# A change to a kernel

A Trainium2 kernel in raw Bass. Each change is traced through the code before it is run; then its result is given, and at the end why.

## The inputs

From the reference program:

~~~python
kernel_name = 'mk_prb_d2_jaxref_r8_2739e7'
~~~

The reference program's inputs, by name, type and shape:

~~~text
L0_attn_hidden_states: float32 [4, 512, 256]
L0_attn_w_qkv: float32 [768, 256]
L0_attn_b_qkv: float32 [768]
L0_attn_w_out: float32 [256, 256]
L0_attn_b_out: float32 [256]
L0_ffn_gate_weight: float32 [16, 256]
L0_ffn_w_gate: float32 [16, 256, 176]
L0_ffn_w_up: float32 [16, 256, 176]
L0_ffn_w_down: float32 [16, 176, 256]
L0_ffn_ws_gate: float32 [256, 352]
L0_ffn_ws_up: float32 [256, 352]
L0_ffn_ws_down: float32 [352, 256]
L1_attn_w_qkv: float32 [384, 256]
L1_attn_b_qkv: float32 [384]
L1_attn_w_out: float32 [256, 256]
L1_attn_b_out: float32 [256]
L1_ffn_W1: float32 [7, 256, 256]
L1_ffn_Wg: float32 [7, 256, 256]
L1_ffn_W2: float32 [7, 256, 256]
L1_ffn_Ws1: float32 [256, 256]
L1_ffn_Wsg: float32 [256, 256]
L1_ffn_Ws2: float32 [256, 256]
L1_ffn_gate_w: float32 [256, 7]
L1_ffn_gate_b: float32 [7]
L1_ffn_biases: float32 [7]
~~~

## The kernel

This version passes the check below. Parts that the changes do not touch are left out, as marked.

~~~python
import concourse.bass as bass
from concourse import mybir
from contextlib import ExitStack
P = 128
B, S, H = 4, 512, 256
T = B * S
TT = T // P
KH = H // P
QT = S // P
E0, TOP0, F0, FS0 = 16, 4, 176, 352
E1, TOP1, F1 = 7, 3, 256
NE, TOP, F = (E0, E1), (TOP0, TOP1), (F0, F1)
NPAIR = tuple(-(-(T * k // P + e - 1) // 2) for e, k in zip(NE, TOP))
PAD = 4 * P
ROWS = tuple(-(-2 * n * P // PAD) * PAD for n in NPAIR)
# ... lines 16 to 21 left out
NCH1 = (E1 + 1) * KH
NFS0, NFS1 = 3, F1 // P
# ... lines 24 to 33 left out
def program(nc, x_in, aw0_in, aw1_in, ws0_in, moe0_in, moe1_in, pad_in, const_in, bias_in, out):
# ... lines 35 to 37 left out
    with ctx:
# ... lines 39 to 41 left out
        def sem(name):
            return ctx.enter_context(nc.semaphore(name))
# ... lines 44 to 63 left out
        xt_hi = [place(f"xt_hi{l}", c, [P, KH, T], f32r) for l, c in enumerate((xt0, xt1))]
        xt_lo = [place(f"xt_lo{l}", c + 4096, [P, KH, T], f32r) for l, c in enumerate((xt0, xt1))]
        xn = [place(f"xn{l}", c, [P, TT, HX]) for l, c in enumerate((xn0, xn1))]
# ... lines 67 to 70 left out
        def areas(l, cols):
            e, k = NE[l], TOP[l]
            shapes = {"r8": [TT, 8], "m8": [TT, 8], "i8": [TT, 8], "fi": [TT, k], "oh": [TT, k, e], "mask": [TT, e],
                      "tmp": [TT, k, e], "scan0": [25, e], "scan1": [25, e], "base": [TT, e], "cmpb": [2 * NPAIR[l] * e]}
# ... lines 75 to 83 left out
        w_shared = [[place(f"wsh0_{f}", work0 + 2 * WD * f, [P, 2, WD], f32r) for f in range(NFS0)],
                    [place(f"wsh1_{f}", c, [P, 2, WD], f32r) for f, c in enumerate((xt1 + 8192, on1 + 4104))]]
# ... lines 86 to 91 left out
        xb = [place(f"xb{l}", a, [P, 2, 2, HX]) for l, (a, c) in enumerate(two)]
        xbh = [place(f"xbh{l}", a + 1032, [P, 2, 2 * KH, P], f32r) for l, (a, c) in enumerate(two)]
        xbl = [place(f"xbl{l}", a + 2056, [P, 2, 2 * KH, P], f32r) for l, (a, c) in enumerate(two)]
        sgb = [place(f"sgb{l}", a, [P, 2, F1]) for l, a in enumerate(hidden)]
        hb = [place(f"hb{l}", a + 512, [P, 2, F1]) for l, a in enumerate(hidden)]
        hbh = [place(f"hbh{l}", c, [P, 2, 2 * KH, P], f32r) for l, (a, c) in enumerate(two)]
        hbl = [place(f"hbl{l}", c + 1024, [P, 2, 2 * KH, P], f32r) for l, (a, c) in enumerate(two)]
        yb = [place(f"yb{l}", c + 2048, [P, 2, 2, H]) for l, (a, c) in enumerate(two)]
        yg = [[place(f"yg{l}_{b}", c, [P, TOP[l], QT, H]) for b, c in enumerate(at)] for l, at in
              enumerate(((xt1, xt1 + 8192, on1, M + 15872), [M + TOP[1] * QT * H * b for b in range(B)]))]
        shared = (work0 + 4608, M + 12288)
        hs_hi = [place(f"hs_hi{l}", c, [P, 4, S], f32r) for l, c in enumerate(shared)]
        hs_lo = [place(f"hs_lo{l}", c + 2048, [P, 4, S], f32r) for l, c in enumerate(shared)]
        sgs = [place(f"sgs{l}", c + 4096, [P, 2, S]) for l, c in enumerate(shared)]
        hhs = [place(f"hhs{l}", c + 5120, [P, 2, S]) for l, c in enumerate(shared)]
        psum = ctx.enter_context(nc.psum_tensor("psum", [P, 8, 512], f32))
# ... lines 108 to 110 left out
        before, ones = const[:, CF0:CF0 + P], const[:, CF0 + P:CF0 + 2 * P]
# ... lines 112 to 145 left out
        qk_hi, qk_lo = tr(4, S), tr(4, S)
        v_hi, v_lo = tr(QT, H), tr(QT, H)
        p_hi, p_lo = tr(QT, S), tr(QT, S)
        c_hi, c_lo = tr(KH, S), tr(KH, S)
        vt = tf(KH, S)
        prob = tf(QT, S)
# ... lines 152 to 154 left out
        qc, kc = tr(KH, 3, S), tr(3, S)
        qs = [tr(S) for _ in range(2)]
        km = [tr(R, S) for _ in range(4)]
        mz = tr(QT, P)
        qm_both = place("qm", on1 + 4104, [P, 2, S], f32r)
        qm = [qm_both[:, n, :] for n in range(2)]
        kv = tf(S)
        va = tf(QT, NG * 32)
        pt = [tf(R, S), tf(R, S), place("pt2", M + 32848, [P, R, S])]
        ot = tf(S)
        mx = tf(2, QT * R)
        rec = place("rec", SM + 2560, [P, QT * R, 2])
        lt = [place("lt0", rt0 + 5088, [P, B, S]), work_f1[:, 1536:1536 + T].rearrange("p (b t) -> p b t", b=B)]
        s_x, s_c = [sem(f"s_xin{b}") for b in range(B)], sem("s_c")
        s_lt, s_lx, s_zero, s_nm = (sem(n) for n in ("s_lt", "s_lx", "s_zero", "s_nm"))
        s_raw, s_split, s_wh = sem("s_raw"), sem("s_split"), sem("s_wh")
        s_dve, s_xb, s_ve, s_rt = sem("s_dve"), sem("s_xb"), sem("s_ve"), sem("s_rt")
        s_xn, s_xnT, s_xh, s_xl = sem("s_xn"), sem("s_xnT"), sem("s_xh"), sem("s_xl")
        s_lg, s_ex, s_exd, s_lc = sem("s_lg"), sem("s_ex"), sem("s_exd"), sem("s_lc")
        a_pj, a_hi, a_lo, a_vt, a_vx = sem("a_pj"), sem("a_hi"), sem("a_lo"), sem("a_vt"), sem("a_vx")
        a_vh, a_vl, a_sc, a_m, a_n = sem("a_vh"), sem("a_vl"), sem("a_sc"), sem("a_m"), sem("a_n")
# ... lines 176 to 182 stand in the diff
        w_raw, w_hi, w_pool, w_dve = [sem(f"w_raw{i}") for i in range(3)], sem("w_hi"), sem("w_pool"), sem("w_dve")
        m_raw, m_whi, m_wlo, m_ps = [sem(f"m_raw{i}") for i in range(4)], sem("m_whi"), sem("m_wlo"), sem("m_ps")
        m_xb, m_st = ([sem(f"{n}{i}") for i in range(2)] for n in ("m_xb", "m_st"))
        m_ix, m_tx, m_xh, m_xl = (sem(n) for n in ("m_ix", "m_tx", "m_xh", "m_xl"))
        m_u, m_sg, m_h, m_pad = sem("m_u"), sem("m_sg"), sem("m_h"), sem("m_pad")
        m_th, m_hh, m_hl, m_d, m_y = (sem(n) for n in ("m_th", "m_hh", "m_hl", "m_d", "m_y"))
        m_yg, m_fin = [sem(f"m_yg{b}") for b in range(B)], sem("m_fin")
        def pairs(l, n):
            return n + l * NPAIR[0]
        def pairs_by_two(l, step, n):
            return step * (n + l * (NPAIR[0] // 2))
        def blocks_of(l, j):
            return 1 if l == 0 and j == NPAIR[0] - 1 else 2
        def landed(l, i, n):
            before_it = NPAIR[0] // 2 if l else 0
            short = i == (NPAIR[0] - 1) % 2 and n + before_it >= NPAIR[0] // 2
            return 32 * (n + before_it) - (16 if short else 0)
        def tiles(l, n):
            return n + l * B * NFS0
        def batches(l, n):
            return n + l * B
        def layers(l, n):
            return n + l
        def scattered(l, n):
            return n + l * 16 * TT * TOP0
        def choices(l, n):
            return 2 * (n + l * TOP0)
        def sums(l, b):
            return b if l == 0 else B - 1 + b
        b_pj, b_kv, b_hi, b_lo, b_vt, b_va = (sem(n) for n in ("b_pj", "b_kv", "b_hi", "b_lo", "b_vt", "b_va"))
        b_qd, b_kd, b_sn, b_mx = (sem(n) for n in ("b_qd", "b_kd", "b_sn", "b_mx"))
        b_m1, b_m2, b_mt, b_qm, b_st, b_ex = (sem(n) for n in ("b_m1", "b_m2", "b_mt", "b_qm", "b_st", "b_ex"))
        b_km = sem("b_km")
        b_pv, b_ot, b_ox, b_rc, b_on, b_nt = (sem(n) for n in ("b_pv", "b_ot", "b_ox", "b_rc", "b_on", "b_nt"))
        b_nh, b_nl, b_o, b_y = (sem(n) for n in ("b_nh", "b_nl", "b_o", "b_y"))
# ... lines 218 to 230 left out
                return w[:, 0:WD], w[:, WD:2 * WD]
            return w_shared[1][n - E1 * KH][:, 0, :], w_shared[1][n - E1 * KH][:, 1, :]
        def expert0(e):
            return wexp[0][:, e * WE0:(e + 1) * WE0]
        def xt_bank(layer, b, k):
            return ((0, 2), (3, 0), (6, 7), (4, 5))[b][k] if layer == 1 else 2 * b + k
        def routes(b, s):
            return isinstance(b, int) and b == 0 and s == NG
        def turns(s, following):
            never = QT * R
            return {"maxima": 2, "outputs": 11, "values": 12 if s == NG + 1 else never,
                    "project": 13 if following and NG - 3 <= s < NG else never}
        ring, read = {}, []
        def next_bank(engine, use, reader, value):
            if len(read) >= 3:
                engine.wait_ge(*read[-3])
            ring[use] = psum[:, (len(read) + 1) % 3, :]
            read.append((reader, value))
# ... lines 249 to 254 stand in the diff
                sp.dma_start(x[:, b * QT:(b + 1) * QT, :],
                             x_in[b * S:(b + 1) * S, :].rearrange("(p t) h -> p t h", t=QT)).then_inc(s_x[b], 16)
            sp.dma_start(const[:], const_in).then_inc(s_c, 16)
            sp.dma_start(bias[:], bias_in).then_inc(s_c, 16)
            sp.dma_start(raw0[:], aw0_in).then_inc(s_raw, 16)
            sp.dma_start(ws_raw[:], ws0_in.rearrange("(f p) c -> p f c", p=P)).then_inc(m_ws, 16)
            sp.wait_ge(s_split, SPLIT_A0)
            for l in range(2):
                n = ROWS[l] // PAD
                sp.dma_start(xg[l].rearrange("(n p) h -> n p h", p=PAD),
                             pad_in[l * PAD:(l + 1) * PAD, :].unsqueeze(0).broadcast_to([n, PAD, HX])).then_inc(m_init, 16)
            def load_expert(e):
                if e >= 3:
                    low_ready(sp, e - 3)
                sp.dma_start(stage0[:, e % 3, :], moe0_in[e * P:(e + 1) * P, :]).then_inc(w_raw[e % 3], 16)
            def load_first_pairs(l):
                for j in range(2):
                    sp.dma_start(xb[l][:, j], pair_rows(l, j)).then_inc(m_xb[j], 16)
            def load_results(l, b, k):
                r = k * T + b * S
                sp.dma_start(yg[l][b][:, k], yk[l][r:r + S, :].rearrange("(p t) h -> p t h", t=QT)).then_inc(m_yg[b], 16)
            for e in range(9):
                load_expert(e)
            sp.wait_ge(m_scat, scattered(0, 16 * TT * TOP0))
# ... lines 279 to 281 left out
            low_ready(sp, 13)
            low_ready(sp, E0 - 1)
            sp.wait_ge(m_tx, 11)
            sp.dma_start(raw1[0][:], aw1_in[:, 0:AWA]).then_inc(s_raw, 16)
            sp.dma_start(raw1[1][:], aw1_in[:, AWA:AW1]).then_inc(s_raw, 16)
            sp.wait_ge(s_split, SPLIT_A1)
            for i in range(2):
                sp.wait_ge(m_st[i], landed(0, i, NPAIR[0] // 2))
# ... lines 290 to 292 left out
            def stack_keys(u):
                b, g = u // NG, u % NG
                if g == 0:
                    sp.wait_ge(b_lo, 3 * b + (2 if b else 1))
                if u:
                    sp.wait_ge(b_kd, u * R * 16)
                if u < 4:
                    sp.wait_ge(b_km, u + 3)
                else:
                    sp.wait_ge(b_st, 2 * QT * (u - 3))
                for r in range(R):
                    sp.dma_start(km[u % 4][24 * r:24 * r + 24, r, :].bitcast(f32),
                                 kc[g * HD:(g + 1) * HD].bitcast(f32)).then_inc(b_kd, 16)
            def stack_queries(u):
                b, g = u // NG, u % NG
                if g % 4 == 0:
                    sp.wait_ge(b_lo, 3 * b + (3 if g else 1 if b else 2))
                if u:
                    sp.wait_ge(b_qd, u * 16)
                if u >= 2:
                    sp.wait_ge(b_qm, u - 1)
                else:
                    sp.wait_ge(b_km, u + 1)
                sp.dma_start(qs[u % 2][0:24 * R, :].bitcast(f32),
                             qc[g % 4 * 32:g % 4 * 32 + 32, g // 4].bitcast(f32)).then_inc(b_qd, 16)
            for u in range(B * NG):
                stack_keys(u)
                stack_queries(u)
            def load_weights(n):
                if n >= 4:
                    sp.wait_ge(m_wlo, n - 3)
                sp.dma_start(stage1[:, n % 4, :], moe1_in[n * P:(n + 1) * P, :]).then_inc(m_raw[n % 4], 16)
            for n in range(4):
                load_weights(n)
            sp.wait_ge(m_scat, scattered(1, 16 * TT * TOP1))
            sp.wait_ge(b_nt, 2 * B)
            load_first_pairs(1)
            for n in range(4, NCH1):
                load_weights(n)
            for i in range(2):
                sp.wait_ge(m_st[i], landed(1, i, len(range(i, NPAIR[1], 2))))
# ... lines 334 to 345 stand in the diff
            nc.gpsimd.memset(zero[:, 1:2], -0.5).then_inc(s_zero, 1)
            pool.wait_ge(s_zero, 2)
            def high(o, i):
                return nc.gpsimd.tensor_tensor(o, i, zero[:, 0:1].broadcast_to([P, i.shape[1]]), ALU.add)
            def root(layer, b):
                pool.wait_ge(s_ve, layer * B + b + 1)
                nc.gpsimd.tensor_tensor(rs[:, 2, b * QT:(b + 1) * QT], rs[:, 0, b * QT:(b + 1) * QT],
                                        zero[:, 1:2].broadcast_to([P, QT]), ALU.pow).then_inc(s_rt, 1)
            for b in range(B):
                root(0, b)
            def add_bias(layer, t):
                nc.gpsimd.tensor_tensor(x[:, t, :], x[:, t, :], bo[layer], ALU.add).then_inc(s_xb, 1)
            def dispatch(l, n):
                k, t = n // TT, n % TT
                if n == 0:
                    pool.wait_ge(m_slot, layers(l, 1))
                    pool.wait_ge(m_init, 2 * 16)
                    pool.wait_ge(s_xn, (l + 1) * TT)
                if t == 0:
# ... lines 365 to 368 left out
                    nc.gpsimd.tensor_tensor(column(0), token, choice[:, k:k + 1].broadcast_to([P, TT]), ALU.add).then_inc(m_dc, 1)
# ... lines 370 to 374 left out
            def results(l, j):
                pool.wait_ge(m_ix, pairs(l, j + 1))
                pool.wait_ge(m_y, pairs(l, j + 1))
# ... lines 378 to 380 left out
            def low_down(e):
                w, r = expert0(e), stage0[:, e % 3, :]
                pool.wait_ge(w_hi, e + 1)
                down = slice(WR0 - H, WR0)
# ... lines 385 to 392 left out
            def add_results(b):
                pool.wait_ge(m_yg[b], 16 * (TOP0 + TOP1))
                nc.gpsimd.tensor_tensor(yg[1][b][:, 1], yg[1][b][:, 1], yg[1][b][:, 2], ALU.add).then_inc(m_ps, 1)
# ... lines 396 to 402 left out
            for n in range(TT * TOP0):
# ... lines 404 to 411 left out
            for j in range(NPAIR[0]):
# ... lines 413 to 419 left out
                if j == 18:
                    for i, c in enumerate((slice(0, AWA), slice(AWA, AW1))):
# ... lines 422 to 426 left out
            for b in range(B):
                for g in range(NG):
                    pool.wait_ge(b_mt, b * NG + g + 1)
                    u = b * NG + g - 12
                    if 0 <= u < TT:
                        for i in range(TOP1):
                            dispatch(1, u * TOP1 + i)
            for j in range(NPAIR[1]):
# ... lines 435 to 442 left out
        def _(pe):
# ... lines 444 to 454 left out
            def logits(layer, b, o):
                gate_hi, gate_lo = (w0_hi[2], w0_lo[2]) if layer == 0 else (w1_hi[2], w1_lo[2])
                tok = slice(b * S, (b + 1) * S)
# ... lines 458 to 467 left out
            def to_tokens(bank, y_hi, y_lo, w_hi, w_lo, first, last):
                for t in range(QT):
                    tok = slice(t * P, (t + 1) * P)
# ... lines 471 to 478 left out
            def shared_up(l, j, nf):
                k, f = j // nf, j % nf
                if j >= 2:
                    pe.wait_ge(f_h, tiles(l, j - 1))
                tok = slice(k * S, (k + 1) * S)
                for c in range(2):
                    for i in range(KH):
                        col = slice((c * KH + i) * P, (c * KH + i + 1) * P)
                        ins = mm3(psum[:, 2 * c + j % 2, :], w_shared[l][f][:, 0, col], w_shared[l][f][:, 1, col],
                                  xt_hi[l][:, i, tok], xt_lo[l][:, i, tok], i == 0, i == KH - 1)
                ins.then_inc(f_gu, 1)
            def shared_down(l, j, nf):
                k, f = j // nf, j % nf
                pe.wait_ge(f_lo, tiles(l, j + 1))
                if k >= 1 and f == 0:
                    pe.wait_ge(f_y, batches(l, k))
                to_tokens(6, hs_hi[l][:, j % 4, :], hs_lo[l][:, j % 4, :], w_shared[l][f][:, 0, WC:WD], w_shared[l][f][:, 1, WC:WD],
                          f == 0, f == nf - 1).then_inc(f_dn, 1)
            def pair_t(l, j):
                pe.wait_ge(m_xb[j % 2], pairs_by_two(l, 16, j // 2 + 1))
                if j >= 1:
                    pe.wait_ge(m_xl, pairs(l, j))
# ... lines 501 to 505 left out
            def pair_up(l, j, off):
                width = 2 * F[l]
                pe.wait_ge(m_xl, pairs(l, j + 1))
                if j >= 2:
                    pe.wait_ge(m_h, pairs(l, j - 1))
# ... lines 511 to 519 left out
            def hidden_t(l, j):
                pe.wait_ge(m_h, pairs(l, j + 1))
                if j >= 1:
                    pe.wait_ge(m_hl, pairs(l, j))
# ... lines 524 to 528 left out
            def pair_down(l, j, off):
                pe.wait_ge(m_hl, pairs(l, j + 1))
                if j >= 2:
                    pe.wait_ge(m_y, pairs(l, j - 1))
# ... lines 533 to 535 left out
                    hi, lo = ([q[l][:, j % 2, i * KH + c, :] for c in range(KH)] for q in (hbh, hbl))
                    if l == 0:
                        w = [wexp[0][:, bass.ds(off[i] + a, H)] for a in (WR0 - 2 * H, WE0 - H, WR0 - H)]
                        nc.tensor.matmul(o, hi[0], w[0], start=i == 0, stop=False)
                        nc.tensor.matmul(o, hi[0], w[1], start=False, stop=False)
                        nc.tensor.matmul(o, lo[0], w[0], start=False, stop=False)
                        nc.tensor.matmul(o, hi[1], w[2], start=False, stop=False)
                        ins = nc.tensor.matmul(o, lo[1], w[2], start=False, stop=i == last)
                    else:
                        for c in range(KH):
                            w = [wexp[1][:, bass.ds(off[i] + ((2 * c + q) * WD + 2 * F1), H)] for q in range(2)]
                            nc.tensor.matmul(o, hi[c], w[0], start=i == 0 and c == 0, stop=False)
                            nc.tensor.matmul(o, hi[c], w[1], start=False, stop=False)
                            ins = nc.tensor.matmul(o, lo[c], w[0], start=False, stop=i == last and c == KH - 1)
                ins.then_inc(m_d, 1)
            def experts_ready(l, j):
                for e in (2 * j, 2 * j + 1):
                    if e < NE[l]:
                        if l == 0:
# ... lines 555 to 561 stand in the diff
                        banks_free(4)
                        pair_t(l, 0)
                    if j + 1 < NPAIR[l]:
                        pair_t(l, j + 1)
                    if j < NPAIR[l]:
                        offs[j] = [pe.value_load(eid[0:1, 2 * j + i:2 * j + i + 1], min_val=0,
                                                 max_val=(NE[l] - 1) * (WE0, WE1)[l]) for i in range(blocks_of(l, j))]
                        experts_ready(l, j)
                        if j < 2:
                            banks_free(2 * j)
                        pair_up(l, j, offs[j])
                    if 0 <= j - 1 < NPAIR[l]:
                        hidden_t(l, j - 1)
# ... lines 575 to 580 stand in the diff
                tokens_t(0, b)
            def project0(n0, n1, b1, o0):
                for n in range(n0, n1):
                    for i in range(KH):
                        ins = mm3(psum[:, o0 + n - n0, :], w0_hi[0][:, i, n * P:(n + 1) * P], w0_lo[0][:, i, n * P:(n + 1) * P],
                                  xt_hi[0][:, i, bass.ts(b1, S)], xt_lo[0][:, i, bass.ts(b1, S)], i == 0, i == KH - 1)
                    ins.then_inc(a_pj, 1)
            def values_by_key0(b1):
                for t in range(QT):
                    for c in range(KH):
                        ins = nc.tensor.transpose(psum[:, 6 + t // 2, (t % 2) * H + c * P:(t % 2) * H + (c + 1) * P],
                                                  vt[:, c, t * P:(t + 1) * P], ident)
                    if t % 2:
                        ins.then_inc(a_vx, 1)
            def attention0(b, last):
                pe.wait_ge(a_lo, b * 4 + 4)
                for t in range(QT):
                    if t == 2:
                        pe.wait_ge(a_y, b + 1)
                    for i in range(KH):
                        q = slice(t * P, (t + 1) * P)
# ... lines 602 to 636 left out
            shared_up(0, 0, NFS0)
            shared_up(0, 1, NFS0)
            pe.wait_ge(s_lc, 1)
            for j in range(B * NFS0):
                if j + 2 < B * NFS0:
                    shared_up(0, j + 2, NFS0)
# ... lines 643 to 649 left out
            pe.wait_ge(f_y, batches(0, B))
# ... lines 651 to 659 left out
            routed(0, after_attention0)
            pe.wait_ge(m_y, pairs(0, NPAIR[0]))
            NP, NQ = NG * QT * R, NG * QT
            def project(n, b1, o):
                for i in range(KH):
                    ins = mm3(o, w1_hi[0][:, i, n * P:(n + 1) * P], w1_lo[0][:, i, n * P:(n + 1) * P],
                              xt_hi[1][:, i, bass.ts(b1, S)], xt_lo[1][:, i, bass.ts(b1, S)], i == 0, i == KH - 1)
# ... lines 667 to 753 left out
            def sum_results(b, bank):
                pe.wait_ge(m_yg[b], 16 * TOP0)
                for c in range(2):
                    for k in range(1, TOP0):
                        ins = nc.tensor.matmul(psum[:, bank + c, :], ident, yg[0][b][:, k, 2 * c:2 * c + 2, :],
                                               start=(k == 1), stop=(k == TOP0 - 1))
                ins.then_inc(m_ps, 1)
# ... lines 761 to 793 left out
                    ins.then_inc(b_nt, 1)
            pe.wait_ge(b_on, B * NG // 2)
            attention_t(0)
            attention_t(1)
            pe.wait_ge(b_ot, B * NG // 2)
            for t in range(QT):
                ins = nc.tensor.transpose(psum[:, 7, t * P:(t + 1) * P], ot[:, t * P:(t + 1) * P], ident)
            ins.then_inc(b_ox, 1)
            attention_t(2)
            for b in range(B):
                if b == 1:
                    pe.wait_ge(b_on, B * NG // 2 + 1)
                    attention_t(B - 1)
                tok = slice(b * S, (b + 1) * S)
                pe.wait_ge(b_nl, 2 * b + 2)
                for i in range(KH):
                    ins = to_tokens(2 * b, on_hi[:, i, tok], on_lo[:, i, tok], w1_hi[1][:, i, :], w1_lo[1][:, i, :],
                                    i == 0, i == KH - 1)
# ... lines 812 to 821 stand in the diff
                if j + 2 < B * NFS1:
                    shared_up(1, j + 2, NFS1)
                shared_down(1, j, NFS1)
        @block.scalar
        def _(act):
            def copy(o, i):
                return nc.scalar.copy(o, i)
            def high_parts(layer, b):
                for k in range(KH):
                    act.wait_ge(s_xnT, layer * 2 * B + b * KH + k + 1)
                    copy(xt_hi[layer][:, k, b * S:(b + 1) * S], psum[:, xt_bank(layer, b, k), :]).then_inc(s_xh, 1)
            def normalised(layer, b):
                act.wait_ge(s_nm, layer * B + b + 1)
                for t in range(b * QT, (b + 1) * QT):
                    nc.scalar.activation(xn[layer][:, t, 0:H], x[:, t, :], ACT.Identity, scale=rs[:, 4, t:t + 1],
                                         bias=rs[:, 7, t:t + 1]).then_inc(s_xn, 1)
            def logits(layer, b, o):
                act.wait_ge(s_lg, layer * B + b + 1)
                copy(lt[layer][:, b, :], o).then_inc(s_lt, 1)
# ... lines 841 to 854 left out
            def pair_high(l, j):
                act.wait_ge(m_tx, pairs(l, j + 1))
                if j >= 2:
                    act.wait_ge(m_u, pairs(l, j - 1))
                n = blocks_of(l, j) * H
                copy(xbh[l][:, j % 2].rearrange("p c t -> p (c t)")[:, 0:n], psum[:, 4, 0:n]).then_inc(m_xh, 1)
            def pair_silu(l, j):
                act.wait_ge(m_u, pairs(l, j + 1))
                if j >= 1:
                    act.wait_ge(m_h, pairs(l, j))
# ... lines 865 to 867 left out
            def hidden_high(l, j):
                act.wait_ge(m_th, pairs(l, j + 1))
                if j >= 2:
                    act.wait_ge(m_d, pairs(l, j - 1))
                n = blocks_of(l, j) * H
                copy(hbh[l][:, j % 2].rearrange("p c t -> p (c t)")[:, 0:n], psum[:, 5, 0:n]).then_inc(m_hh, 1)
            def pair_out(l, j):
                act.wait_ge(m_d, pairs(l, j + 1))
                if j >= 2:
                    act.wait_ge(m_st[j % 2], landed(l, j % 2, j // 2))
                act.wait_ge(m_ix, pairs(l, j + 1))
# ... lines 879 to 882 left out
            def load_pair(l, j):
                act.wait_ge(m_ix, pairs(l, j - 1))
                act.dma_start(xb[l][:, j % 2, 0:blocks_of(l, j)], pair_rows(l, j)).then_inc(m_xb[j % 2], 16)
            def routed(l, weights):
                pair_high(l, 0)
                load_pair(l, 2)
                for j in range(NPAIR[l] + 2):
                    if j + 1 < NPAIR[l]:
                        pair_high(l, j + 1)
                        if j + 3 < NPAIR[l]:
                            load_pair(l, j + 3)
                    if j < NPAIR[l]:
                        pair_silu(l, j)
                    if 0 <= j - 1 < NPAIR[l]:
                        hidden_high(l, j - 1)
                    if j >= 2:
                        pair_out(l, j - 2)
                    weights(j)
# ... lines 901 to 962 left out
            act.wait_ge(m_scat, scattered(0, 16 * TT * TOP0))
            def more_experts(j):
                for e in {0: (9, 10), 1: (11,), 2: (12,), 3: (13,), 4: (14,), 5: (15,)}.get(j, ()):
                    high_expert(e)
                if j == 20:
                    act.wait_ge(s_raw, 3 * 16)
                    for i, c in enumerate((slice(0, AWA), slice(AWA, AW1))):
                        copy(awr[1][:, c], raw1[i][:]).then_inc(s_wh, 1)
            routed(0, more_experts)
            act.wait_ge(s_split, SPLIT_A1)
            for i in range(2):
                act.wait_ge(m_st[i], landed(0, i, NPAIR[0] // 2))
            for b in range(B):
                for k in (2, 3):
                    r = k * T + b * S
                    act.dma_start(yg[0][b][:, k], yk[0][r:r + S, :].rearrange("(p t) h -> p t h", t=QT)).then_inc(m_yg[b], 16)
            for n in range(2):
                copy(qs[n], zero[:, 0:1].broadcast_to([P, S])).then_inc(b_km, 1)
            for n in range(4):
                copy(km[n], max_rows.unsqueeze(2).broadcast_to([P, R, S])).then_inc(b_km, 1)
# ... lines 983 to 1044 left out
            def weights_high(n):
                act.wait_ge(m_raw[n % 4], 16 * (n // 4 + 1))
                if n >= 10:
                    act.wait_ge(b_o, B)
                if n < E1 * KH:
                    o = wexp[1][:, n * 2 * WD:n * 2 * WD + WD]
                else:
                    o = w_shared[1][n - E1 * KH][:, 0, :]
                copy(o, stage1[:, n % 4, :]).then_inc(m_whi, 1)
            act.wait_ge(m_scat, scattered(1, 16 * TT * TOP1))
            for n in range(2 * B):
                act.wait_ge(b_nt, n + 1)
                b, k = n // KH, n % KH
                copy(on_hi[:, k, b * S:(b + 1) * S], psum[:, n, :]).then_inc(b_nh, 1)
            for n in range(10):
                weights_high(n)
            def more_weights(j):
                for n in (2 * j + 10, 2 * j + 11):
                    if n < NCH1:
# ... lines 1064 to 1069 stand in the diff
            done = [0]
            def then(ins):
                done[0] += 1
                ins.then_inc(s_dve, 1)
                dve.wait_ge(s_dve, done[0])
            def moments(layer, b):
                for t in range(b * QT, (b + 1) * QT):
                    ins = v.bn_stats(st[:, t, :], x[:, t, :])
                then(ins)
                for t in range(b * QT, (b + 1) * QT):
                    ins = v.bn_aggr(mv[:, t, :], st[:, t, :])
                then(ins)
                tiles = slice(b * QT, (b + 1) * QT)
                v.tensor_scalar(rs[:, 0, tiles], mv[:, tiles, 1], EPS, None, ALU.add).then_inc(s_ve, 1)
            def root(layer, b):
                tiles = slice(b * QT, (b + 1) * QT)
                ve, r0, t1, rstd = (rs[:, i, tiles] for i in (0, 2, 3, 4))
                dve.wait_ge(s_rt, layer * B + b + 1)
                then(v.tensor_tensor(t1, r0, r0, ALU.mult))
                then(v.tensor_tensor(t1, t1, ve, ALU.mult))
                then(v.tensor_scalar(t1, t1, -0.5, 1.5, ALU.mult, ALU.add))
# ... lines 1091 to 1093 left out
            def low_parts(layer, b):
                for k in range(KH):
                    dve.wait_ge(s_xh, layer * 2 * B + b * KH + k + 1)
                    tok = slice(b * S, (b + 1) * S)
                    v.tensor_tensor(xt_lo[layer][:, k, tok], psum[:, xt_bank(layer, b, k), :], xt_hi[layer][:, k, tok].bitcast(f32),
                                    ALU.subtract).then_inc(s_xl, 1)
            def take_logits(layer, ne):
# ... lines 1101 to 1104 left out
                else:
                    v.tensor_tensor(lg[:, :, 0:ne], logits, gate_b.unsqueeze(1).broadcast_to([P, TT, ne]),
                                    ALU.add).then_inc(s_lc, 1)
                dve.wait_ge(s_lc, layer + 1)
            def add_to_tokens(tiles, bank):
                return v.tensor_tensor(x[:, tiles, :], x[:, tiles, :],
                                       psum[:, bank:bank + 2, :].rearrange("p c (t h) -> p (c t) h", h=H), ALU.add)
# ... lines 1112 to 1122 left out
            def mask_steps(l):
                e, k, q = NE[l], TOP[l], rt[l]
                p, r8, m8, i8, fi, oh, mask = pr[:, :, 0:e], q["r8"], q["m8"], q["i8"], q["fi"], q["oh"], q["mask"]
                if l == 1:
                    note(v.memset(r8[:], -3.0e38))
                    yield
                dve.wait_ge(s_exd, l + 1)
                note(v.reduce_sum(sm1, p, AX.X))
                yield
                noted()
                note(v.reciprocal(mx1, sm1))
                yield
                noted()
                note(v.tensor_tensor(p, p, mx1.unsqueeze(2).broadcast_to([P, TT, e]), ALU.mult))
                yield
                noted()
                if l == 1:
                    note(v.tensor_tensor(r8[:, :, 0:e], p, route_b.unsqueeze(1).broadcast_to([P, TT, e]), ALU.add))
                    yield
                    noted()
                ranked = lg if l == 0 else r8
                for t in range(TT):
                    note(v.max(m8[:, t, :], ranked[:, t, :]))
                    yield
                    noted()
                    note(v.max_index(i8[:, t, :], m8[:, t, :], ranked[:, t, :]))
                    yield
                noted()
                note(v.tensor_copy(fi[:], i8[:, :, 0:k]))
                yield
# ... lines 1153 to 1156 left out
                yield
                noted()
                v.reduce_sum(mask[:], oh[:].rearrange("p t k e -> p t e k"), AX.X).then_inc(m_mask, 1)
                yield
# ... lines 1161 to 1169 left out
            def slot_steps(l):
                e, k, q, nb = NE[l], TOP[l], rt[l], 2 * NPAIR[l]
# ... lines 1172 to 1174 left out
                yield
                noted()
                for n, d in enumerate((1, 2, 4, 8)):
                    a, c = scan[n % 2], scan[(n + 1) % 2]
                    note(v.tensor_tensor(c[:, 8:25, :], a[:, 8:25, :], a[:, 8 - d:25 - d, :], ALU.add))
                    yield
# ... lines 1181 to 1184 left out
                yield
                noted()
                note(v.reduce_sum(nblk, cb, AX.X))
                yield
# ... lines 1189 to 1192 left out
                yield
                noted()
                note(v.reduce_sum(first_block, ce, AX.X))
                yield
                noted()
                note(v.tensor_tensor(base[:], base[:], scan[0][:, 8:24, :], ALU.add))
                yield
                noted()
                note(v.scalar_tensor_tensor(out=base[:], in0=first_block.unsqueeze(1).broadcast_to([P, TT, e]),
                                            scalar=float(P), in1=base[:], op0=ALU.mult, op1=ALU.add))
                yield
                noted()
                note(v.tensor_tensor(tmp[:], oh[:], base[:].unsqueeze(2).broadcast_to([P, TT, k, e]), ALU.mult))
                yield
                noted()
                note(v.reduce_sum(fi[:], tmp[:], AX.X))
                yield
                noted()
                note(v.tensor_copy(slot[l][:], fi[:].rearrange("p t k -> p (t k)")))
                yield
                note(v.tensor_tensor(tmp[:], oh[:], p.unsqueeze(2).broadcast_to([P, TT, k, e]), ALU.mult))
                yield
# ... lines 1215 to 1217 left out
                yield
                noted()
                if l == 1:
                    note(v.reduce_sum(mx1, weight, AX.X))
                    yield
                    noted()
                    note(v.reciprocal(sm1, mx1))
                    yield
                    noted()
                    note(v.tensor_tensor(weight, weight, sm1.unsqueeze(2).broadcast_to([P, TT, k]), ALU.mult))
                    yield
                    noted()
                at = q["cmpb"][0:1, :].rearrange("p (b e) -> p b e", e=e)
                note(v.tensor_tensor(at, blocks[0:1, 0:nb].unsqueeze(2).broadcast_to([1, nb, e]),
                                     first_block[0:1].unsqueeze(1).broadcast_to([1, nb, e]), ALU.is_ge))
                yield
                noted()
                note(v.reduce_sum(small[0:1, 0:nb], at, AX.X))
                yield
                noted()
                v.tensor_scalar(eid[0:1, 0:nb], small[0:1, 0:nb], -1.0, float((WE0, WE1)[l]),
                                ALU.add, ALU.mult).then_inc(m_slot, 1)
                dve.wait_ge(m_slot, layers(l, 1))
                yield
            def shared(l, nf, between):
# ... lines 1243 to 1249 stand in the diff
                    if j % nf == 0 and j:
                        add_shared(j // nf - 1)
                    between(j, 0)
                    dve.wait_ge(f_hi, tiles(l, j + 1))
                    v.tensor_tensor(hs_lo[l][:, j % 4, :], hhs[l][:, j % 2, :], hs_hi[l][:, j % 4, :].bitcast(f32),
                                    ALU.subtract).then_inc(f_lo, 1)
                    between(j, 1)
                add_shared(B - 1)
            def pair_index(l, j):
                dve.wait_ge(m_xb[j % 2], pairs_by_two(l, 16, j // 2 + 1))
                if j >= 8:
                    dve.wait_ge(m_st[j % 2], landed(l, j % 2, j // 2 - 3))
                nb = blocks_of(l, j)
                v.tensor_copy(dest[:, j % 8, 0:nb], xb[l][:, j % 2, 0:nb, H:H + 1].rearrange("p n o -> p (n o)"))
                v.tensor_copy(share[:, j % 8, 0:nb], xb[l][:, j % 2, 0:nb, H + 1:HX].rearrange("p n o -> p (n o)")).then_inc(m_ix, 1)
            def pair_low(l, j):
                dve.wait_ge(m_xh, pairs(l, j + 1))
                n = blocks_of(l, j) * H
                v.tensor_tensor(xbl[l][:, j % 2].rearrange("p c t -> p (c t)")[:, 0:n], psum[:, 4, 0:n],
                                xbh[l][:, j % 2].rearrange("p c t -> p (c t)")[:, 0:n].bitcast(f32), ALU.subtract).then_inc(m_xl, 1)
            def pair_hidden(l, j):
                dve.wait_ge(m_sg, pairs(l, j + 1))
                if j >= 1:
                    dve.wait_ge(m_th, pairs(l, j))
# ... lines 1274 to 1277 left out
                v.tensor_tensor(hb[l][:, 0:nb, 0:F[l]], sgb[l][:, 0:nb, 0:F[l]], g[:, :, F[l]:2 * F[l]], ALU.mult).then_inc(m_h, 1)
            def hidden_low(l, j):
                dve.wait_ge(m_hh, pairs(l, j + 1))
# ... lines 1281 to 1283 left out
            def routed(l, weights):
                pair_index(l, 0)
                pair_low(l, 0)
                for j in range(NPAIR[l] + 1):
                    if j + 1 < NPAIR[l]:
                        pair_index(l, j + 1)
                        pair_low(l, j + 1)
                    if j < NPAIR[l]:
                        pair_hidden(l, j)
                    if j >= 1:
                        hidden_low(l, j - 1)
                    weights(j)
            def combine0(b, bank):
                dve.wait_ge(f_y, batches(0, b + 1))
                dve.wait_ge(s_xb, TT)
                dve.wait_ge(m_yg[b], 16 * TOP0)
                tiles = slice(b * QT, (b + 1) * QT)
                for k in range(1 if b else TOP0):
                    noted()
                    note(v.tensor_tensor(x[:, tiles, :], x[:, tiles, :], yg[0][b][:, k], ALU.add))
                if b:
                    dve.wait_ge(m_ps, sums(0, b))
                    noted()
# ... lines 1307 to 1315 stand in the diff
                        yield
                noted()
            def projections(b1, o0, between=lambda n: None):
                for n in range(4):
                    dve.wait_ge(a_hi, b1 * 4 + (n + 1))
                    v.scalar_tensor_tensor(out=qk_lo[:, n, :], in0=psum[:, o0 + n, :], scalar=bq0[:, n:n + 1],
                                           in1=qk_hi[:, n, :].bitcast(f32), op0=ALU.add, op1=ALU.subtract).then_inc(a_lo, 1)
                    between(n)
            for b in range(B):
                dve.wait_ge(s_x[b], 16)
                moments(0, b)
                if b >= 1:
                    root(0, b - 1)
            low_parts(0, 0)
            root(0, B - 1)
            low_parts(0, 1)
            dve.wait_ge(s_wh, 1)
            v.tensor_tensor(awr[0][:, AW0:2 * AW0], raw0[:], awr[0][:, 0:AW0].bitcast(f32),
                            ALU.subtract).then_inc(s_split, 1)
# ... lines 1335 to 1339 left out
            def routing0(j, half):
# ... lines 1341 to 1343 left out
                if j == 7 and half == 0:
                    place_totals(0, psum[:, 4, :])
                if (7, 0) <= (j, half) <= (9, 0):
                    for _ in range(3):
                        next(to_slots, None)
                if (j, half) == (B * NFS0 - 1, 1):
# ... lines 1350 to 1352 left out
            dve.wait_ge(f_y, batches(0, B))
# ... lines 1354 to 1362 left out
            def attention0(b, last):
# ... lines 1364 to 1375 left out
                for t in range(QT):
                    dve.wait_ge(a_ph, b * QT + (t + 1))
                    q = slice(t * P, (t + 1) * P)
# ... lines 1379 to 1389 left out
                add_to_tokens(bass.ts(b, QT), 2).then_inc(a_y, 1)
            v.memset(sm[:, 3, 0:1], 0.0).then_inc(a_y, 1)
            values_by_key0(0)
            def low_expert(e):
                w, r = expert0(e), stage0[:, e % 3, :]
                dve.wait_ge(w_hi, e + 1)
                down = slice(WR0 - H, WR0)
# ... lines 1397 to 1403 left out
            dve.wait_ge(m_scat, scattered(0, 16 * TT * TOP0))
# ... lines 1405 to 1409 left out
            routed(0, more_experts)
# ... lines 1411 to 1425 left out
            def compact(n, b1, o, at):
                dve.wait_ge(b_hi, b1 * 3 + (at + 1))
                if n < 2:
                    v.scalar_tensor_tensor(out=qc[:, n, 2, :], in0=o, scalar=bq1[:, n:n + 1],
                                           in1=qc[:, n, 0, :].bitcast(f32), op0=ALU.add, op1=ALU.subtract).then_inc(b_lo, 1)
# ... lines 1431 to 1449 left out
            def stage(b, s, last, early={}):
# ... lines 1451 to 1453 left out
                for i in range(QT * R):
# ... lines 1455 to 1462 left out
                    if i == turn["maxima"] + 1 and s >= 1:
                        dve.wait_ge(b_mt, b * NG + s)
                        v.tensor_tensor(qm[(s - 1) % 2], ring["maxima", b * NG + s - 1], qs[(s - 1) % 2].bitcast(f32),
                                        ALU.add).then_inc(b_qm, 1)
# ... lines 1467 to 1509 left out
            dve.wait_ge(m_scat, scattered(1, 16 * TT * TOP1))
            for n in range(2 * B):
                dve.wait_ge(b_nh, n + 1)
                b, k = n // KH, n % KH
                v.tensor_tensor(on_lo[:, k, b * S:(b + 1) * S], psum[:, n, :], on_hi[:, k, b * S:(b + 1) * S].bitcast(f32),
                                ALU.subtract).then_inc(b_nl, 1)
            def low_chunk(n):
                w_high, w_low = chunk(n)
                dve.wait_ge(m_whi, n + 1)
                v.tensor_tensor(w_low, stage1[:, n % 4, :], w_high.bitcast(f32), ALU.subtract).then_inc(m_wlo, 1)
            for b in range(B):
                low_chunk(2 * b)
                low_chunk(2 * b + 1)
                dve.wait_ge(b_o, b + 1)
                add_to_tokens(slice(b * QT, (b + 1) * QT), 2 * b).then_inc(b_y, 1)
            dve.wait_ge(b_y, B)
            low_chunk(8)
            low_chunk(9)
            def more_weights(j):
                for n in (2 * j + 10, 2 * j + 11):
                    if n < NCH1:
                        low_chunk(n)
            routed(1, more_weights)
            dve.wait_ge(s_xb, 2 * TT)
            def all_results():
                for b in range(B):
                    for _ in combine1(b):
                        yield
                    v.memset(rs[:, 7, b:b + 1], 0.0).then_inc(m_fin, 1)
# ... lines 1539 to 1545 stand in the diff
                pass
def kernel(**inputs):
    import numpy as np
    import concourse.bacc as bacc
    from concourse.bass_utils import run_bass_kernel_spmd
    a = {k: np.ascontiguousarray(v) for k, v in inputs.items()}
    zeros = lambda *s: np.zeros(s, np.float32)
    def halves(w):
        return w.reshape(KH, P, -1).transpose(1, 0, 2).reshape(P, -1)
    def columns(vec):
        return vec.reshape(-1, P).T
    aw0 = np.concatenate([halves(a["L0_ffn_gate_weight"].T), halves(a["L0_attn_w_qkv"].T),
                          halves(a["L0_attn_w_out"].T)], 1)
    gate1 = np.concatenate([a["L1_ffn_gate_w"], zeros(H, 1)], 1)
    aw1 = np.concatenate([halves(gate1), halves(a["L1_attn_w_qkv"].T), halves(a["L1_attn_w_out"].T)], 1)
    def shared(gate, up, down):
        n = gate.shape[1]
        pad = -n % P
        gate, up = (np.concatenate([w, zeros(H, pad)], 1) for w in (gate, up))
# ... lines 1565 to 1592 left out
    const[:, CF - 5 - TT:CF - 5] = np.arange(TT) // QT * S + np.arange(P)[:, None] * QT + np.arange(TT) % QT
# ... lines 1594 to 1614 left out
    return r.results[0]["out_0"].reshape(B, S, H)
~~~

## The check

Each version is built for the chip and then run in the instruction-level simulator with its race detector on. The run must end, and the outputs must be finite and agree with the reference within bounds. A version can fail by a data race, a semaphore race, a deadlock, NaN or inf, wrong values, a read of memory that it has not written, or a refusal by the build. The simulator fills memory that was never written with NaN and refuses most reads of bytes that still belong to an earlier tile. The race detector takes semaphore waits and drains, with what follows from them, as order. Queue order serves between TensorE's matmuls and transposes, except in the row-tile case below; on another engine it does not order a compute instruction's write after an earlier compute instruction's read, whatever the distance. It also counts as data races, when nothing orders them, two engines on one PSUM bank and 32-partition quadrant, reads included; two matmuls from different row tiles of one tiling mode into one bank and quadrant; and two Pool instructions in which different Q7 cores both read or both write the same 16 partitions, the cores being counted from each operand's start partition. A wait on an engine's compute instruction covers its earlier compute instructions. Most reads of SBUF or PSUM bytes last written under another tensor's name are refused, padding included.

## Change 1, to the kernel above

~~~diff
--- before.py
+++ after.py
@@ -176,7 +176,7 @@
         a_e, a_r, a_p, a_pt, a_ph, a_pl = (sem(n) for n in ("a_e", "a_r", "a_p", "a_pt", "a_ph", "a_pl"))
         a_cx, a_ch, a_cl, a_o, a_y = (sem(n) for n in ("a_cx", "a_ch", "a_cl", "a_o", "a_y"))
         f_gu, f_s, f_h, f_hi, f_lo, f_dn, f_y = (sem(n) for n in ("f_gu", "f_s", "f_h", "f_hi", "f_lo", "f_dn", "f_y"))
-        s_out = sem("s_out")
+        s_out, f_half = sem("s_out"), sem("f_half")
         m_mask, m_pre, m_tot, m_slot = (sem(n) for n in ("m_mask", "m_pre", "m_tot", "m_slot"))
         m_init, m_dc, m_scat = sem("m_init"), sem("m_dc"), sem("m_scat")
         m_ws, m_wsh, m_wsl = sem("m_ws"), sem("m_wsh"), sem("m_wsl")
@@ -249,6 +249,8 @@
             return ring[use]
         def pair_rows(l, j):
             return xg[l][j * 2 * P:(j * 2 + blocks_of(l, j)) * P, :].rearrange("(n p) h -> p n h", p=P)
+        def out_rows(b):
+            return out[b * S:(b + 1) * S, :].rearrange("(p t) h -> p t h", t=QT)
         @block.sync
         def _(sp):
             for b in range(B):
@@ -334,12 +336,14 @@
             for b in range(B):
                 for k in range(TOP1):
                     load_results(1, b, k)
-            for b in range(B):
+            for b in range(B - 1):
                 sp.wait_ge(f_y, batches(1, b + 1))
                 sp.wait_ge(m_fin, b + 1)
-                sp.dma_start(out[b * S:(b + 1) * S, :].rearrange("(p t) h -> p t h", t=QT),
-                             x[:, b * QT:(b + 1) * QT, :]).then_inc(s_out, 16)
-            sp.wait_ge(s_out, 16 * B)
+                sp.dma_start(out_rows(b), x[:, b * QT:(b + 1) * QT, :]).then_inc(s_out, 16)
+            sp.wait_ge(f_half, 1)
+            sp.wait_ge(m_fin, B)
+            sp.dma_start(out_rows(B - 1)[:, 0:2], x[:, TT - QT:TT - 2, :]).then_inc(s_out, 16)
+            sp.wait_ge(s_out, 16 * (B + 1))
         @block.gpsimd
         def _(pool):
             nc.gpsimd.memset(zero[:, 0:1], 0.0).then_inc(s_zero, 1)
@@ -555,7 +559,7 @@
                             low_ready(pe, e)
                         else:
                             pe.wait_ge(m_wlo, KH * (e + 1))
-            def routed(l, banks_free):
+            def routed(l, banks_free, before_last=lambda: None):
                 offs = {}
                 for j in range(NPAIR[l] + 2):
                     if j == 0:
@@ -575,6 +579,8 @@
                     if j >= 2:
                         if j == 2:
                             banks_free(6)
+                        if j == NPAIR[l] + 1:
+                            before_last()
                         pair_down(l, j - 2, offs[j - 2])
             pe.wait_ge(s_c, 32)
             for b in range(B):
@@ -812,10 +818,11 @@
                 ins.then_inc(b_o, 1)
             def after_outputs(bank):
                 pe.wait_ge(b_y, bank // 2 + 1)
-            routed(1, after_outputs)
-            pe.wait_ge(m_wlo, NCH1)
-            pe.wait_ge(m_h, pairs(1, NPAIR[1]))
-            shared_up(1, 0, NFS1)
+            def first_shared():
+                pe.wait_ge(m_wlo, NCH1)
+                pe.wait_ge(m_h, pairs(1, NPAIR[1]))
+                shared_up(1, 0, NFS1)
+            routed(1, after_outputs, first_shared)
             shared_up(1, 1, NFS1)
             pe.wait_ge(m_y, pairs(1, NPAIR[1]))
             for j in range(B * NFS1):
@@ -1064,6 +1071,9 @@
                         weights_high(n)
             routed(1, more_weights)
             shared(1, NFS1)
+            act.wait_ge(m_fin, B)
+            act.wait_ge(f_y, batches(1, B))
+            act.dma_start(out_rows(B - 1)[:, 2:4], x[:, TT - 2:TT, :]).then_inc(s_out, 16)
         @block.vector
         def _(dve):
             v = nc.vector
@@ -1243,7 +1253,13 @@
                 def add_shared(k):
                     noted()
                     dve.wait_ge(f_dn, tiles(l, (k + 1) * nf))
-                    add_to_tokens(slice(k * QT, (k + 1) * QT), 6).then_inc(f_y, 1)
+                    if l == 0 or k < B - 1:
+                        add_to_tokens(slice(k * QT, (k + 1) * QT), 6).then_inc(f_y, 1)
+                        return
+                    for c, done_half in enumerate((f_half, f_y)):
+                        half = x[:, k * QT + 2 * c:k * QT + 2 * c + 2, :]
+                        v.tensor_tensor(half, half, psum[:, 6 + c, :].rearrange("p (t h) -> p t h", h=H),
+                                        ALU.add).then_inc(done_half, 1)
                 for j in range(B * nf):
                     dve.wait_ge(f_s, tiles(l, j + 1))
                     v.tensor_tensor(hhs[l][:, j % 2, :], sgs[l][:, j % 2, :], psum[:, 2 + j % 2, :], ALU.mult).then_inc(f_h, 1)
@@ -1307,9 +1323,12 @@
                     note(add_to_tokens(tiles, bank))
                 noted()
             def combine1(b):
-                dve.wait_ge(f_y, batches(1, b + 1))
-                dve.wait_ge(m_ps, sums(1, b + 1))
+                if b < 2:
+                    dve.wait_ge(f_y, batches(1, b + 1))
+                dve.wait_ge(m_yg[b], 16 * (TOP0 + TOP1))
                 for k in range(2):
+                    if k:
+                        dve.wait_ge(m_ps, sums(1, b + 1))
                     noted()
                     note(v.tensor_tensor(x[:, b * QT:(b + 1) * QT, :], x[:, b * QT:(b + 1) * QT, :], yg[1][b][:, k], ALU.add))
                     if k == 0:
@@ -1539,7 +1558,7 @@
                     yield
             to_tokens = all_results()
             def add_results(j, half):
-                if j >= 3 and j % 2:
+                if j >= 3:
                     next(to_tokens, None)
             shared(1, NFS1, add_results)
             for _ in to_tokens:
~~~

### Trace

1. Hunks in order.
- Semaphore `f_half` is added.
- `out_rows(b)` names the output view.
- SP stores batches 0 to 2 as before, then after `f_half` and `m_fin` stores tokens 12:14 of `x`. The final wait becomes 16·5.
- PE `routed` gains `before_last`, called ahead of the last `pair_down`. `first_shared` moves two waits and `shared_up(1, 0)` there (banks 0 and 2, `f_gu`).
- Act gets the store of `x` tokens 14:16 after `m_fin` and `f_y`.
- DVE `add_shared(3)` of layer 1 splits into bank 6 (`f_half`) and bank 7 (`f_y`).
- `combine1` waits on `f_y` only for b < 2. It waits on `m_yg[b]` before k=0 and on `m_ps` before k=1.
- `add_results` advances the generator on every call from j=3.

2. Semaphore budget. The printed declarations come to about 125 names, list entries counted singly. One more stays under the 256 hardware semaphores on the core, of which some are reserved, that the Trainium skill's architecture page states. `f_half` has one increment and one wait, for 1.

3. Generator schedule. `all_results` yields once inside `combine1` after k=0 and once after the `m_fin` memset, so two steps per batch. NFS1 = 256//128 = 2, so j runs 0 to 7.
- (3,0) and (3,1) handle b=0.
- (4,0) and (4,1) handle b=1.
- (5,0) and (5,1) handle b=2.
- (6,0) and (6,1) handle b=3.
- (7,0) exhausts the generator; `next(..., None)` makes (7,1) harmless.

`add_shared(0)`, (1) and (2) come at j=2, 4 and 6, ahead of `between(j, 0)`. `add_shared(3)` comes after the loop.

4. Could DVE wait on its own later increment? b=0 at (3,0) waits `batches(1,1)` = 5, which is 4 from layer 0 plus `add_shared(0)` at j=2. b=1 at (4,0) waits 6, and `add_shared(1)` was issued just before at j=4. For b=2 and b=3 a wait for 7 or 8 would stand ahead of its own producer, and `if b < 2` leaves exactly those out. No self-wait is left.

5. Does the missing `f_y` wait let two DVE updates of one `x` slice run unordered? For b=2, combine writes tokens 8:12 at (5,0) under `note` and again at (5,1), and `combine1` ends with `noted()`. `add_shared(2)` at j=6 begins with `noted()`. For b=3 the combine ends at (6,1), and `add_shared(3)` begins with `noted()`. The helper bodies are left out. Their use between dependent steps of `mask_steps` shows a wait on the last noted instruction, and the last write to the slice carries `note`. For b=0 and b=1 the shared addition comes first without a note, and the kept `f_y` wait orders it. The order of additions changes, which moves only rounding. Earlier writers of `x` are behind `dve.wait_ge(b_y, B)` and `dve.wait_ge(s_xb, 2 * TT)`.

6. Is `yg[1][b][:, 0]` present at k=0? `m_yg[b]` receives 4·16 in layer 0 (`combine0` waits 64) and 3·16 in layer 1 from `load_results(1, b, k)`. The wait is 16·7 = 112, the full count, which is what the Trainium skill's DMA page demands before data counts as landed. Pool meanwhile does `yg[1][b][:, 1] += yg[1][b][:, 2]`, disjoint from index 0. At k=1 DVE waits `sums(1,b+1)` = 4+b: three PE increments, then b+1 from Pool. Index 1 is read after Pool's write.

7. Can the earlier blocking at (3,0) form a cycle? `m_yg[0]` needs SP's `m_st` totals, which need Pool's scatters, which need `m_y` from Act's `pair_out`. Act finishes `routed(1)` before entering `shared`. The last `pair_out(1, 26)` needs `m_d`, from `pair_down(1, 26)`, whose `m_hl` DVE produced inside `routed(1)`. None waits on a shared tile after j=2.

8. PE move. NPAIR[1] = ceil((48+6)/2) = 27, so the last turn is j=28. There neither `pair_up` nor `hidden_t` runs, and `hidden_t(26)` ran at j=27. `first_shared` waits `m_wlo` 16: DVE issues chunks 10 to 15 at its turns 0 to 2, and Act their high halves likewise. `m_h` for all pairs was already awaited by `hidden_t(26)`. Neither wait depends on `pair_down(26)`, so both are met.

9. Does `shared_up(1, 0)` hit a bank in use? It writes psum banks 0 and 2. The `pair_up` bank lines are left out, but their consumers finish with `m_h`, on which all 27 are awaited, and Act's read precedes `m_sg`, which precedes `m_h`. The transposes for pairs are copied from banks 4 and 5. The `pair_down` target line is left out; `banks_free(6)` ahead of the first one marks banks 6 and 7. The wait for all `m_y` still precedes `shared_down`, which writes those.

10. `f_gu` for tile 0 no longer implies that `pair_down(26)` is complete. Could Act's or DVE's shared buffers overwrite something that matmul reads? Act reaches `shared` after `pair_out(26)`, which did `act.wait_ge(m_d, pairs(l, j + 1))`; DVE's `hhs` write waits on `f_s` from Act. So the order returns through Act. `w_shared[1][0]` is complete at `m_wlo` 16, and both its halves are under its own names.

11. Split addition. `to_tokens(6, …)` covers four token blocks of 256, two per 512-word bank. c=0 takes `x[:, 12:14]` with bank 6, c=1 takes `x[:, 14:16]` with bank 7. Both shapes are [P,2,256] with one PSUM input, legal for VectorE. `f_dn` for the final tile is awaited first, so PE no longer writes these banks. The halves are disjoint. `f_y` rises four times in layer 1, to 8; PE asks at most `batches(1,3)` = 7.

12. Stores. SP for b=2 waits `f_y` 7 and `m_fin` 3. The combine came earlier, and the `f_y` instruction is the last writer of tokens 8:12. The b=3 first half waits `f_half`, set by the last writer of 12:14. Act waits `f_y` 8, set by the last writer of 14:16. `out_rows(3)[:, 0:2]` and `[:, 2:4]` match those slices and do not overlap. `s_out` gets 3+1+1 = 5 stores, 80 in all, and SP waits exactly the total, so sharing it between queues creates no partial threshold. Both issuers are HWDGE engines, a plain copy being legal on each.

13. Weighing. No fault emerges from the printed lines. The riskiest new access is the combine of batches 2 and 3 ahead of their shared addition, closed by `noted()` at the end of `combine1` and at the head of `add_shared`. Next is the `shared_up(1, 0)` write ahead of the final `pair_down`, closed by the `m_h` wait and by Act's `m_d` wait. The forecast is that the version passes, with the omitted bank and helper lines as the remaining doubt.

Verdict before the run: it passes the check (chance of passing: 90 in 100).

### Result

The version passed the check. It also gave the right result on a Trainium2 chip.

## Why change 1 passed

A near version failed with a data race:

~~~text
RaceCondition: Single-core race (core 0)
READ(x_49) without proper synchronization with prior op WRITE(x_49) which is DVE instruction #1517, but this READ is only synchronized with DVE instructions through #1515.
Prior Instruction I-20773 : DVE TensorTensor wait:S[f_dn]>=14 out=[dt.float32@x_49_set:[[4096, 128], [1, 1024]]] in=[dt.float32@x_49_set:[[4096, 128], [1, 1024]], dt.float32@psum_set+3072:[[4096, 128], [1, 1024]]] op=AluOpType.add  update:S[f_y]++1
[cut]
~~~

From that version to this one:

~~~diff
--- before.py
+++ after.py
@@ -1324,8 +1324,10 @@
                 noted()
             def combine1(b):
-                dve.wait_ge(m_ps, sums(1, b + 1))
-                if b:
-                    dve.wait_ge(f_y, batches(1, b))
+                if b < 2:
+                    dve.wait_ge(f_y, batches(1, b + 1))
+                dve.wait_ge(m_yg[b], 16 * (TOP0 + TOP1))
                 for k in range(2):
+                    if k:
+                        dve.wait_ge(m_ps, sums(1, b + 1))
                     noted()
                     note(v.tensor_tensor(x[:, b * QT:(b + 1) * QT, :], x[:, b * QT:(b + 1) * QT, :], yg[1][b][:, k], ALU.add))
@@ -1555,8 +1557,7 @@
                     v.memset(rs[:, 7, b:b + 1], 0.0).then_inc(m_fin, 1)
                     yield
-                    yield
             to_tokens = all_results()
             def add_results(j, half):
-                if j >= 2:
+                if j >= 3:
                     next(to_tokens, None)
             shared(1, NFS1, add_results)
~~~

After the attention output, layer 1 adds two more things into each batch's `x` slice on DVE: the shared result (`add_shared`, signalled by `f_y`, for the first half of batch 3 by `f_half`) and the expert results (`combine1`). `noted()` waits on the last noted instruction and covers nothing issued after it, and the shared addition is not noted for any batch. Batches 0 and 1 are combined after it, so `dve.wait_ge(f_y, batches(1, b + 1))`, for 5 and 6, is their order.

The near version had `if b:` with `batches(1, b)`, so batch 0 had no `f_y` wait. Its message names a writer waiting `f_dn` >= 14 (12 + 2), adding PSUM at 3072 (bank 6) into the first 1024 columns: `add_shared(0)`. The reader is not printed; likely it is `combine1(0)`'s k=0 addition, issued at (2,0) right after.

The wait also needs the new schedule. With three yields per batch from j=2, batch 1 began at (3,1), ahead of `add_shared(1)` at j=4, where a wait for 6 would have blocked its own producer (not run). Two yields from j=3 start it at (4,0). Batches 2 and 3 are combined first, and `add_shared` opens with `noted()`.

The rule comes from the check and the message: DVE queue order does not order this read after the write. The Trainium skill's VectorE page likewise says DRAIN does not make such a read safe.

The trace in hindsight. The forecast was right. Step 5 decided it: the shared addition comes first "without a note, and the kept `f_y` wait orders it", and that wait is what the near version lacks for batch 0. Step 4 supplied the values 5 and 6 and why batches 2 and 3 are left out. Step 13 ranked the batch 2 and 3 combine as riskiest, while the run shows batch 0's order failing; step 5 had covered it.

The recount agrees: 125 semaphores before `f_half`, 27 pairs, last turn 28, `m_yg` 112, `s_out` 80.

Steps 5 (`noted`) and 9 (`pair_up` and `pair_down` banks) rested on left-out lines, and step 6 partly on left-out calls; the pass settles these doubts for the checker, and the chip gave right results.

To carry over. When additions into one buffer on DVE are reordered, check for each trip that a wait covering the earlier write (for its own count or for a later DVE compute instruction) or an explicit drain stands before the later read, since a helper that waits on noted instructions misses a write signalled elsewhere after the last noted one. Check too that the producer is issued ahead of the wait on the same queue.
